# A change to a kernel

A Trainium2 kernel in raw Bass. Each change is traced through the code before it is run; then its result is given, and at the end why.

## The inputs

The reference program's inputs, by name, type and shape:

~~~text
x: float32 [3125, 256]
src: int32 [103125]
dst: int32 [103125]
edge_attr_2: float32 [103125, 2]
edge_type_16: int32 [103125]
L0_gnn_W_forward: float32 [64, 256]
L0_gnn_W_reverse: float32 [64, 256]
L0_gnn_attn_forward: float32 [1, 4, 64]
L1_gnn_W_self: float32 [256, 256]
L1_gnn_W_neigh: float32 [256, 256]
L2_gnn_Wf: float32 [16, 256, 256]
L2_gnn_Wb: float32 [16, 256, 256]
L2_gnn_loop_weight: float32 [256, 256]
L2_gnn_forward_bias: float32 [256]
L2_gnn_backward_bias: float32 [256]
L2_gnn_self_bias: float32 [256]
L3_gnn_W_P_w: float32 [256, 128]
L3_gnn_W_P_b: float32 [128]
L3_gnn_W_pos: float32 [1, 128]
L3_gnn_q1: float32 [128, 128]
L3_gnn_k1: float32 [128, 128]
L3_gnn_v1: float32 [128, 128]
L3_gnn_ln1_s: float32 [128]
L3_gnn_ln1_b: float32 [128]
L3_gnn_q2: float32 [128, 128]
L3_gnn_k2: float32 [128, 128]
L3_gnn_v2: float32 [128, 128]
L3_gnn_ln2_s: float32 [128]
L3_gnn_ln2_b: float32 [128]
L3_gnn_inv_w: float32 [128, 256]
L3_gnn_inv_b: float32 [256]
~~~

## The kernel

This version passes the check below. Parts that the changes do not touch are left out, as marked.

~~~python
import struct
from contextlib import ExitStack
import concourse.bass as bass
from concourse import mybir
def gnn_program(nc, x, src, dst, src_real, etype, attr, wf, wr, wft, wrt, attnt, w_self, w_neigh, rel_f, rel_b, loop_w,
                bias_f, bias_b, bias_self, wp, wp_b, w_pos, q1, k1, v1, ln1_s, ln1_b, q2, k2, v2, ln2_s, ln2_b,
                inv_w, inv_b, out, layers=4):
    f32, i32 = mybir.dt.float32, mybir.dt.int32
    ALU, ACT, AX = mybir.AluOpType, mybir.ActivationFunctionType, mybir.AxisListType
    P = 128
    N, C = 3125, 256
    NP = x.shape[0]
    NB = NP // P
# ... lines 14 to 43 left out
    with ctx:
# ... lines 45 to 49 left out
        def sem(name):
            if name not in sems:
                sems[name] = ctx.enter_context(nc.semaphore(name))
            return sems[name]
        def after(eng, name, value):
            if not (isinstance(value, int) and value <= 0):
                eng.wait_ge(sem(name), value)
# ... lines 57 to 75 left out
        acc = sb("acc", [P, 6600])
# ... lines 77 to 80 left out
        xts = sb("xts", [P, 5, 256])
# ... lines 82 to 84 left out
        ident = sb("ident", [P, P])
# ... lines 86 to 107 left out
        ps = ctx.enter_context(nc.psum_tensor("ps", [P, 8, 512], f32))
# ... lines 109 to 126 left out
        key_i = acc[:, 0:EC].bitcast(i32)
        kb_i = acc[:, EC:2 * EC].bitcast(i32)
        other_i = acc[:, 3 * EC:4 * EC].bitcast(i32)
        etype_i = acc[:, 4 * EC:5 * EC].bitcast(i32)
        prod = acc[:, 5 * EC:6 * EC]
# ... lines 132 to 134 left out
        scratch_gd = [acc[:, i * EC:(i + 1) * EC] for i in (2, 3, 4, 6)]
# ... lines 136 to 164 left out
        tab1 = acc[:, 0:5 * 512]
# ... lines 166 to 189 left out
        decoded.append(xts[:, 1:5, :].rearrange("p a b -> p (a b)")[:, 0:T].bitcast(i32))
# ... lines 191 to 255 left out
        def adder(dve, s, block, n, width, before=None):
            of_tile = tile_blocks(block, n, mybir.EngineType.DVE)
            sums, adds = G // SUMS[s], G // ADDS[s]
            def add(k):
# ... lines 260 to 266 left out
                added = nc.vector.tensor_tensor(acc[:, bass.ds(b * width, width)], acc[:, bass.ds(b * width, width)],
# ... lines 268 to 313 left out
        def dense_act(act, s):
            src_sb, width, _ = DENSE[s]
            def stage_block(it, j):
                nc.scalar.activation(xs[:, j, 0:width], src_sb[:, bass.ds((5 * it + j) * width, width)],
                                     ACT.Copy).then_inc(sem("block_xs"), 1)
            def body(it, more=True):
                for j in range(5):
                    after(act, "block_out", first[s] + 5 * it + j - 4)
                    after(act, "block_tr", first[s] + 5 * it + j + 1)
                    nc.scalar.activation(xts[:, j, 0:width], ps[:, j % 2, 0:width], ACT.Copy)\
# ... lines 324 to 326 left out
                if s == "d0":
                    for j in range(5):
                        after(act, "block_out", first[s] + 5 * it + j + 1)
                        nc.scalar.activation(
                            node_sc[:, bass.ds(5 * it + j, 1), :, :].rearrange("p b w a -> p (b w) a"),
                            ps[:, 2 + j, 0:2 * ROW0].rearrange("p (w c) -> p w c", w=2)[:, :, F0:ROW0], ACT.Copy)\
                            .then_inc(sem("d0_sc"), 1)
                        nc.scalar.activation(tab0[:, bass.ds((5 * it + j) * (2 * ROW0), 2 * ROW0)], ps[:, 2 + j, 0:2 * ROW0],
                                             ACT.Copy).then_inc(sem("block_ev"), 1)
# ... lines 336 to 342 left out
        def dense_pe(pe, s, weights):
            _, width, wide = DENSE[s]
            kin = width // P
            def product(it, j):
                after(pe, "block_xt", first[s] + 5 * it + j + 1)
                after(pe, "block_ev", first[s] + 5 * it + j - 4)
                for k in range(kin):
                    last = nc.tensor.matmul(ps[:, 2 + j, 0:wide], xts[:, j, k * P:(k + 1) * P],
                                            weights[:, k, 0:wide], start=(k == 0), stop=(k == kin - 1))
                last.then_inc(sem("block_out"), 1)
            def body(it):
                for j in range(5):
                    after(pe, "block_xs", first[s] + 5 * it + j + 1)
                    after(pe, "block_xt", first[s] + 5 * it + j - (1 if j else 0))
                    for k in range(kin):
                        last = nc.tensor.transpose(ps[:, j % 2, k * P:(k + 1) * P], xs[:, j, k * P:(k + 1) * P],
                                                   ident[:, :])
# ... lines 360 to 568 left out
        def all_max_dve(dve, name, out, link):
# ... lines 570 to 572 left out
            link(nc.vector.tensor_scalar(small[0:HEADS, 16:16 + HEADS], ident[0:HEADS, 0:HEADS], small[0:HEADS, 8:9], None, ALU.mult))
# ... lines 574 to 576 left out
        def all_max_pe(pe, name):
            pe.wait_ge(sem("all_max"), ALL_MAX[name])
            nc.tensor.transpose(ps[0:HEADS, 7, 0:P], small[:, 0:HEADS], ident[:, :]).then_inc(sem("all_max_rows"), 1)
# ... lines 580 to 584 left out
        def e0_act(act, s):
            def reverse(n, h):
                after(act, of(s, "e0_ms"), n - R + 1)
                after(act, of(s, f"rows_ready{h}"), gathered(s, n, h))
                for k in range(G):
                    last = nc.scalar.activation(lin0[:, h, k, :], rows4[:, h, k, ROW0:2 * ROW0], ACT.Copy,
                                                scale=slots_d[:, bass.ds(n * (G * KD) + (k * KD + 4), 1)])
                last.then_inc(sem(of(s, "e0_reverse")), 1)
            def exponents(n, h):
# ... lines 594 to 598 left out
                for k in range(G):
                    for a in range(HEADS_DVE, HEADS):
                        last = nc.scalar.activation(msgA[:, h, k, a * F0:(a + 1) * F0], ms0[:, h, k, 0:F0], ACT.Copy,
# ... lines 602 to 631 left out
                nc.vector.tensor_tensor(ms0[:, h, :, :], rows4[:, h, :, 0:ROW0], bc(rec[:, :, 3:4], [P, G, ROW0]), ALU.mult)
                add(0)
                after(dve, of(s, "e0_reverse"), n + 1)
                dve.drain()
                nc.vector.tensor_tensor(ms0[:, h, :, :], ms0[:, h, :, :], lin0[:, h, :, :], ALU.add)\
                    .then_inc(sem(of(s, "e0_ms")), 1)
                if s == "e0":
                    nc.vector.tensor_tensor(rec[:, :, 2], rec[:, :, 2], tile_block[:, bass.ds(n * G, G)], ALU.subtract)
                after(dve, of(s, "e0_ms"), n + 1)
                own = ms0[:, h, :, F0:ROW0]
                raw = raw0.rearrange("p (g a) -> p g a", a=HEADS)
                nc.vector.scalar_tensor_tensor(raw, own, 0.2, own, ALU.mult, ALU.max)
                add(1)
                dve.drain()
                nc.vector.tensor_tensor(sc0[:, h, :].rearrange("p (g a) -> p g a", a=HEADS), raw,
                                        bc(shift.unsqueeze(1), [P, G, HEADS]), ALU.subtract).then_inc(sem(of(s, "e0_scores")), 1)
                after(dve, of(s, "group_sum"), n - R + 1)
                places = bc(rec[:, :, 2:3], [P, G, P])
                heres = bc(iota[:, :].unsqueeze(1), [P, G, P])
                nc.vector.tensor_tensor(onehot[:, h, 0:G // 2, :], heres[:, 0:G // 2, :], places[:, 0:G // 2, :], ALU.is_equal)
                add(2)
                nc.vector.tensor_tensor(onehot[:, h, G // 2:G, :], heres[:, G // 2:G, :], places[:, G // 2:G, :], ALU.is_equal)
                if h == R - 1:
                    dve.drain()
                    nc.vector.tensor_tensor(max0[:, :], max0[:, :], sc0.rearrange("p r w -> p (r w)"), ALU.max)
                add(3)
            def finish():
                weighted(NG - 1, (NG - 1) % R)
                add_group(dve, s, block_d, NG - 2, W0D)
                add_group(dve, s, block_d, NG - 1, W0D)
                dve.wait_ge(sem(of(s, "group_added")), NG)
            return step, finish
        CHUNKS = [(0, 2), (2, 5), (5, 10), (10, 15), (15, 20), (20, 25)]
        CHUNK_OF = [c for c, (a, b) in enumerate(CHUNKS) for _ in range(a, b)]
        STARTS = {a: c for c, (a, b) in enumerate(CHUNKS)}
        LASTS = {b - 1: c for c, (a, b) in enumerate(CHUNKS)}
        STRETCH = {"t2": 0, "t3": 1, "t4": 2}
        NORMED = {"t0": 0, "t1": 1, "t2": 2, "t3": 3, "t4": 4, "t5": 0}
        def tr(s, name):
            return ("t5_" if s == "t5" else "t_") + name
        def per_norm(s, value):
            return NB * NORMED[s] + value
        def per_block(s, value):
            return NB * STRETCH[s] + value
        def per_chunk(s, value):
            return len(CHUNKS) * NORMED[s] + value
        def slots_after(lag):
            steps = []
            for m in range(NB):
                steps.append(max(CHUNKS[CHUNK_OF[m]][1] - 1 + lag, steps[-1] + 1 if steps else 0))
            return {step: m for m, step in enumerate(steps)}
        chain = [0]
        def done(ins):
            chain[0] += 1
            ins.then_inc(sem("vector"), 1)
            return chain[0]
        def link(ins):
            nc.vector.wait_ge(sem("vector"), done(ins))
        OUT_BANKS = 6
        def out_bank(m):
            return 2 + m % OUT_BANKS
        def first_norm_dve(dve, o0, den, link):
            for c, (a, b) in enumerate(CHUNKS):
                part, x_part = o0[:, a:b, :], x3[:, a:b, :]
                link(nc.vector.tensor_tensor(part.rearrange("p b (a f) -> p b a f", f=F0), part.rearrange("p b (a f) -> p b a f", f=F0),
                                             bc(den[:, a:b, :].unsqueeze(3), [P, b - a, HEADS, F0]), ALU.mult))
                link(nc.vector.tensor_tensor(x_part, x_part, part, ALU.add))
                stats = [stats_block("t0", m, x_of(m)) for m in range(a, b)]
                if c > 0:
                    scale_chunk(dve, "t0", c - 1)
                for m in range(a, b):
                    mean_block(dve, "t0", m, stats[m - a])
            scale_chunk(dve, "t0", len(CHUNKS) - 1)
        def top_rows_dve(dve):
            ops = [0]
            def step(ins):
                ins.then_inc(sem("d1_top"), 1)
                ops[0] += 1
                return ops[0]
            for i in range(0, NB, 2):
                pair = range(i, min(i + 2, NB))
# ... lines 713 to 719 stand in the diff
                    for m in pair:
                        after(dve, "d1_top", last.get(m, 0))
                        dve.nop(nofuse=True)
                        last[m] = step(nc.vector.max(top8[:, m % 2 * 2 + r % 2, :], left[m]))
                    for m in pair:
                        after(dve, "d1_top", last[m])
                        dve.nop(nofuse=True)
                        last[m] = step(nc.vector.match_replace(work[m], top8[:, m % 2 * 2 + r % 2, :], left[m], LOWEST))
                        left[m] = work[m]
                for m in pair:
                    after(dve, "d1_top", last[m])
                    if m // 5 > 1 and m % 5 < 2:
                        after(dve, f"top_stored{m // 5 % 2}", 16 * (m // 10))
                    nc.vector.scalar_tensor_tensor(tab1[:, m % 10 * C:(m % 10 + 1) * C], left[m], LOWEST,
                                                   ps[:, out_bank(m), C:2 * C], ALU.is_equal, ALU.mult).then_inc(sem("block_ev"), 1)
        def top_rows_act(act):
            def turned(m):
# ... lines 737 to 742 stand in the diff
                for m in range(a, b):
# ... lines 744 to 751 stand in the diff
                after(pe, "d1_xt", m - 1)
                for k in range(2):
                    last = nc.tensor.transpose(ps[:, m % 2, k * P:(k + 1) * P], x_of(m)[:, k * P:(k + 1) * P], ident[:, :])
                last.then_inc(sem("d1_turned"), 1)
            def product(m):
# ... lines 757 to 765 stand in the diff
                    turn(m)
                if m > 0:
                    product(m - 1)
        SLOT2, SLOT3 = slots_after(3), slots_after(2)
        STEPS2, STEPS3 = max(SLOT2) + 4, max(SLOT3) + 4
        def moments_in(store):
            return (store[:, 0:NB * 6].rearrange("p (b w) -> p b w", w=6), store[:, NB * 6:NB * 8].rearrange("p (b w) -> p b w", w=2),
                    store[:, NB * 8:NB * 9], store[:, NB * 9:NB * 10], store[:, NB * 10:NB * 11])
        MOMENTS = {"t0": moments_in(moments), "t1": moments_in(moments), "t2": moments_in(moments), "t3": moments_in(moments), "t4": moments_in(moments), "t5": moments_in(big1)}
        def stats_block(s, m, src):
            stat6, _, _, _, _ = MOMENTS[s]
            return done(nc.vector.bn_stats(stat6[:, m, :], src))
        def mean_block(dve, s, m, stats):
            stat6, mean_var, _, _, _ = MOMENTS[s]
            after(dve, "vector", stats)
            nc.vector.bn_aggr(mean_var[:, m, :], stat6[:, m, :]).then_inc(sem(tr(s, "mean")), 1)
        def root_chunk(act, s, c, eps):
            a, b = CHUNKS[c]
            _, mean_var, std, _, _ = MOMENTS[s]
            after(act, tr(s, "mean"), per_norm(s, b))
            nc.scalar.activation(std[:, a:b], mean_var[:, a:b, 1], ACT.Sqrt, bias=eps).then_inc(sem(tr(s, "root")), 1)
        def scale_chunk(dve, s, c):
            a, b = CHUNKS[c]
            _, mean_var, std, rstd, shifted = MOMENTS[s]
            after(dve, tr(s, "root"), per_chunk(s, c + 1))
            link(nc.vector.reciprocal(rstd[:, a:b], std[:, a:b]))
            nc.vector.scalar_tensor_tensor(shifted[:, a:b], mean_var[:, a:b, 0], -1.0, rstd[:, a:b], ALU.mult, ALU.mult)\
                .then_inc(sem(tr(s, "scale")), 1)
        def norm_block(act, s, m, dst, src):
            _, _, _, rstd, shifted = MOMENTS[s]
            after(act, tr(s, "scale"), per_chunk(s, CHUNK_OF[m] + 1))
            nc.scalar.activation(dst, src, ACT.Identity, bias=shifted[:, m:m + 1], scale=rstd[:, m:m + 1])\
                .then_inc(sem(tr(s, "normed")), 1)
        def x_of(m):
            return x_sb[:, m * C:(m + 1) * C]
        def emb_of(m):
            return emb[:, m * D:(m + 1) * D]
        def kv_of(m):
            return big1[:, m * 2 * D:(m + 1) * 2 * D]
        def q_of(m):
            return q_sb[:, m * D:(m + 1) * D]
        def xt_of(m, k):
            return xts[:, m % 5, k * P:(k + 1) * P]
        def embt_of(m):
            return xs[:, m % 5, 0:P]
        XT_BANK, ET_BANK, Q_BANK, KV_BANK, Y_BANK = [0, 1], [2, 3], [4, 5], [6, 7], [2, 3, 4, 5]
        def kv_act(act, s, m):
            after(act, tr(s, "kv"), per_block(s, m + 1))
            nc.scalar.activation(kv_of(m), ps[:, KV_BANK[m % 2], 0:2 * D], ACT.Copy).then_inc(sem(tr(s, "tabled")), 1)
        def project_pe(pe, s, m, weights):
            after(pe, tr(s, "embt"), per_block(s, m + 1))
            after(pe, tr(s, "q_out"), per_block(s, m - 1))
            nc.tensor.matmul(ps[:, Q_BANK[m % 2], 0:D], embt_of(m), weights[:, 0:D], start=True, stop=True)\
                .then_inc(sem(tr(s, "q")), 1)
            after(pe, tr(s, "tabled"), per_block(s, m - 1))
            nc.tensor.matmul(ps[:, KV_BANK[m % 2], 0:2 * D], embt_of(m), weights[:, D:3 * D], start=True, stop=True)\
                .then_inc(sem(tr(s, "kv")), 1)
        def clear_sums(pool, ready):
            pool.wait_ge(sem(ready), NB)
            pool.memset(acc[:, 0:NB * W3], 0.0).then_inc(sem("acc_zero"), 1)
        UNITS = [tuple(range(m, min(m + 2, NB))) for m in range(0, NB, 2)]
        UNIT_AT = {step: UNITS[m // 2] for step, m in SLOT2.items() if m in (UNITS[m // 2][-1],)}
        TURN_BANK = [5, 6, 7]
        def project_out(dve, q, m, s):
            g = m // 5
            slot = (s * (NB // 5) + g) % 2
            after(dve, "pf_mm", NB * q + m + 1)
            if m % 5 == 0:
                if isinstance(q, int):
                    after(dve, f"pf_stored{slot}", 32 * ((q * (NB // 5) + g) // 2))
                else:
                    after(dve, f"pf_stored{slot}", (q - s) * (16 * (NB // 5)) + 32 * ((s * (NB // 5) + g) // 2))
            nc.vector.tensor_tensor(
                projtab[:, slot, m % 5, :].rearrange("p (r c) -> p r c", r=2),
                ps[:, m % 5, :].rearrange("p (r c) -> p r c", r=2),
                bc(bias[:, 1, :].unsqueeze(1), [P, 2, C]), ALU.add).then_inc(sem("pf_ev"), 1)
        def project_in(pe, q, m, s):
            after(pe, "pf_ev", NB * q + m - 4)
            for k in range(2):
                last = nc.tensor.matmul(ps[:, m % 5, :], xt_all[:, k, m * P:(m + 1) * P], wring[:, s, k, :],
                                        start=(k == 0), stop=(k == 1))
            last.then_inc(sem("pf_mm"), 1)
        def relate_dve(dve):
            a1 = acc[:, 0:NB * C].rearrange("p (b w) -> p b w", w=C)
# ... lines 850 to 853 left out
            for s in range(STEPS2):
                if s < NB:
                    nc.vector.scalar_tensor_tensor(x_of(s), a1[:, s, 0:C], share[:, s:s + 1], x_of(s), ALU.mult, ALU.add)\
                        .then_inc(sem("t1_x"), 1)
                if 0 <= s - 1 < NB:
                    after(dve, "t1_x", s)
                    stats[s - 1] = stats_block("t1", s - 1, x_of(s - 1))
# ... lines 861 to 866 left out
        def relate_act(act):
            def turned(u):
                after(act, "xt_turned", u[-1] + 1)
                nc.scalar.activation(xt_all[:, :, u[0] * P:(u[-1] + 1) * P].rearrange("p k (i n) -> p i k n", n=P),
                                     ps[:, TURN_BANK[u[0] // 2 % 3], 0:len(u) * C].rearrange("p (i k n) -> p i k n", k=2, n=P),
                                     ACT.Copy).then_inc(sem("xt_all"), len(u))
            for s in range(STEPS2):
                if s - 2 in LASTS:
                    root_chunk(act, "t1", LASTS[s - 2], EPS5)
                if s in SLOT2:
                    norm_block(act, "t1", SLOT2[s], x_of(SLOT2[s]), x_of(SLOT2[s]))
                if s - 1 in UNIT_AT:
                    turned(UNIT_AT[s - 1])
        def relate_pe(pe):
            def turn(m):
                after(pe, tr("t1", "normed"), per_norm("t1", m + 1))
                after(pe, "xt_all", m // 2 * 2 - 4)
                for k in range(2):
                    last = nc.tensor.transpose(ps[:, TURN_BANK[m // 2 % 3], (m % 2 * 2 + k) * P:(m % 2 * 2 + k + 1) * P],
                                               x_of(m)[:, k * P:(k + 1) * P], ident[:, :])
# ... lines 887 to 896 left out
        def self_pe(pe, m):
            bank = SELF_BANK
            after(pe, "self_out", m)
            nc.tensor.matmul(ps[:, bank, 0:C], ident[:, :], x_of(m), start=True, stop=False)
# ... lines 901 to 903 left out
        def self_act(act, m):
            after(act, "self_mm", m + 1)
            nc.scalar.activation(x_of(m), ps[:, SELF_BANK, 0:C], ACT.Copy).then_inc(sem("self_out"), 1)
# ... lines 907 to 917 left out
        def enter_dve(dve):
            a2 = acc[:, 0:NB * (C + 1)].rearrange("p (b w) -> p b w", w=C + 1)
# ... lines 920 to 932 left out
            for s in range(STEPS2):
                if s < NB:
                    nc.vector.scalar_tensor_tensor(x_of(s), a2[:, s, 0:C], share[:, s:s + 1], x_of(s), ALU.mult, ALU.add)\
                        .then_inc(sem("t2_x"), 1)
                if 0 <= s - 1 < NB:
                    after(dve, "t2_x", s)
                    stats[s - 1] = stats_block("t2", s - 1, x_of(s - 1))
# ... lines 940 to 947 left out
        def enter_act(act):
            def turned(m):
                after(act, tr("t2", "x_t"), per_block("t2", m + 1))
                after(act, "t2_p", m - 4)
                nc.scalar.activation(xts[:, m % 5, :], ps[:, XT_BANK[m % 2], 0:C], ACT.Copy).then_inc(sem("t2_xt"), 1)
# ... lines 953 to 957 left out
            for s in range(STEPS2):
                if s - 2 in LASTS:
                    root_chunk(act, "t2", LASTS[s - 2], EPS5)
                if s in SLOT2:
                    norm_block(act, "t2", SLOT2[s], x_of(SLOT2[s]), x_of(SLOT2[s]))
# ... lines 963 to 968 left out
        def enter_pe(pe):
            def turn(m):
                after(pe, tr("t2", "normed"), per_norm("t2", m + 1))
                after(pe, "t2_xt", m - 1)
                for k in range(2):
                    last = nc.tensor.transpose(ps[:, XT_BANK[m % 2], k * P:(k + 1) * P], x_of(m)[:, k * P:(k + 1) * P], ident[:, :])
# ... lines 975 to 981 left out
            def project(m):
                after(pe, tr("t2", "embt"), per_block("t2", m + 1))
                after(pe, tr("t2", "q_out"), per_block("t2", m - 1))
                nc.tensor.transpose(ps[:, Q_BANK[m % 2], 0:D], embt_of(m), ident[:, :])
# ... lines 986 to 997 left out
        a3 = acc[:, 0:NB * W3].rearrange("p (b w) -> p b w", w=W3)
# ... lines 999 to 1054 left out
        def turn_emb(pe, s, m):
            after(pe, tr(s, "normed"), per_norm(s, m + 1))
            after(pe, tr(s, "embt"), per_block(s, m - 1))
            nc.tensor.transpose(ps[:, XT_BANK[m % 2], 0:P], emb_of(m), ident[:, :]).then_inc(sem(tr(s, "x_t")), 1)
# ... lines 1059 to 1066 left out
        def leave_dve(dve):
            s = "t4"
            stats, shares = {}, {0: shares_chunk(dve, 0)}
            for n in range(LAST_STEPS):
# ... lines 1071 to 1081 left out
                if n - 3 in SLOT3:
                    after(dve, "t5_x", SLOT3[n - 3] + 1)
                    stats["x", SLOT3[n - 3]] = stats_block("t5", SLOT3[n - 3], x_of(SLOT3[n - 3]))
# ... lines 1085 to 1088 left out
        def leave_act(act):
# ... lines 1090 to 1095 left out
            def summed(m):
                after(act, "t5_y", m + 1)
                nc.scalar.activation(x_of(m), ps[:, Y_BANK[m % 4], 0:C], ACT.Copy).then_inc(sem("t5_x"), 1)
# ... lines 1099 to 1103 left out
            for n in range(LAST_STEPS):
# ... lines 1105 to 1114 left out
                if n in done:
                    norm_block(act, "t5", done[n], x_of(done[n]), x_of(done[n]))
        def leave_pe(pe):
            def result(m):
                after(pe, tr("t4", "embt"), per_block("t4", m + 1))
                after(pe, "t5_x", m - 3)
                nc.tensor.matmul(ps[:, Y_BANK[m % 4], 0:C], ident[:, :], x_of(m), start=True, stop=False)
# ... lines 1122 to 1137 left out
        def att_act(act, s):
            start = NG * ATTENTIONS.index(s)
            def transposed(n, h):
                after(act, "att_tr", start + n + 1)
                nc.scalar.activation(oneT[:, h, :, :], ps[:, h % 2, :].rearrange("p (g e) -> p g e", g=G), ACT.Copy)\
# ... lines 1143 to 1155 left out
        def att_pe(pe, s):
            start = NG * ATTENTIONS.index(s)
            def transposes(n, h):
                after(pe, "tile_onehot", onehots0[s] + n + 1)
                after(pe, "att_oneT", start + n - 1)
                for k in range(G):
                    last = nc.tensor.transpose(ps[:, h % 2, k * P:(k + 1) * P], onehot[:, h, k, :], ident[:, :])
# ... lines 1163 to 1367 left out
        def _(pool):
            pool.iota(iota_i[:, :], [[1, P]], base=0, channel_multiplier=0).then_inc(sem("iota"), 1)
            pool.iota(iota_t_i, [[1, T]], base=0, channel_multiplier=0).then_inc(sem("iota"), 1)
            pool.memset(ident[:, :], 0.0).then_inc(sem("consts"), 1)
# ... lines 1372 to 1375 left out
            pool.affine_select(out=ident[:, :], in_=ident[:, :], compare_op=ALU.not_equal, fill=1.0, base=0,
# ... lines 1377 to 1424 left out
        def _(act):
            act.wait_ge(sem("w0_scores"), 1)
            for k in range(2):
                nc.scalar.activation(wring[:, 0, k, F0:ROW0], ps[:, 2, k * HEADS:(k + 1) * HEADS], ACT.Copy)
                last = nc.scalar.activation(wring[:, 0, k, ROW0 + F0:2 * ROW0], ps[:, 2, (2 + k) * HEADS:(3 + k) * HEADS], ACT.Copy)
# ... lines 1430 to 1441 left out
            if layers > 2:
                relate_act(act)
                def pb_xt(m, q):
                    if q == PAIRS // 2:
                        after(act, "pb_mm", m * PAIRS)
                        nc.scalar.activation(xts[:, 0, :].rearrange("p (k n) -> p k n", k=2), xt_all[:, :, bass.ds(m * P, P)],
                                             ACT.Copy).then_inc(sem("pb_xt"), 1)
                groups_beside(act, lambda n, h: None, pb_xt)
                act.wait_ge(sem("loop_loaded"), 16 * 3)
                nc.scalar.activation(w_loop, w_loop, ACT.Copy, scale=2.0).then_inc(sem("loop_twice"), 1)
# ... lines 1452 to 1462 left out
        def _(dve):
# ... lines 1464 to 1480 left out
            link(nc.vector.tensor_reduce(falls[:, 0:1], prod[:, 0:EC - 1], AX.X, ALU.max))
            link(nc.vector.tensor_tensor(falls[:, 0:1], falls[:, 0:1], falls[:, 1:2], ALU.add))
            for b in range(BINS):
                count_bin(dve, b)
            dve.wait_ge(sem("gd_count"), BINS)
            dve.wait_ge(sem("gs_filled"), 16)
            link(nc.vector.tensor_copy(iota_t, iota_t_i))
            sort_tiles(dve, link)
            both = attr_sb.rearrange("p (f w) -> p w f", w=2)
            link(nc.vector.tensor_reduce(small[:, 0:2], both, AX.X, ALU.max))
            link(nc.vector.tensor_reduce(small[:, 2:4], both, AX.X, ALU.min))
            dve.sem_inc(sem("attr_ranged"), 1)
            dve.wait_ge(sem("sort_blocks"), 1)
            link(nc.vector.tensor_copy(unsorted[:, 0:1], ps[0:1, 0, FALLS:FALLS + 1]))
            link(nc.vector.tensor_scalar(in_order[:, 0:1], ps[0:1, 0, FALLS:FALLS + 1], 0.0, None, ALU.is_equal))
            first_f = rows[0:1, :, :].rearrange("p a b -> p (a b)")[:, 2 * EC:2 * EC + T]
            for half in range(2):
                link(nc.vector.tensor_scalar(first_f[:, half * (T // 2):(half + 1) * (T // 2)], ps[0:1, 6 + half, 0:T // 2],
                                             float(-OFF), in_order[:, 0:1], ALU.add, ALU.mult))
            link(nc.vector.scalar_tensor_tensor(first_f, iota_t[0:1, :], float(P), first_f, ALU.mult, ALU.add))
            link(nc.vector.tensor_scalar(tile_first, first_f, float(OFF), None, ALU.add))
            dve.sem_inc(sem("gd_known"), 1)
            blocks_of_tiles(dve, link)
            ranking = nc.vector.value_load(unsorted[0:1, 0:1])
            with dve.If(ranking != 0):
                with dve.Fori(0, BINS) as b:
                    rank_bin(dve, b, sem("gd_rank"))
                nc.vector.tensor_copy(row_d, scratch_gd[3]).then_inc(sem("gd_rows"), 1)
                dve.wait_ge(sem("gd_rows"), 1)
            link(nc.vector.tensor_scalar(small[:, 2:4], small[:, 2:4], -1.0, None, ALU.mult))
            all_max_dve(dve, "ranges", ranges, link)
            link(nc.vector.tensor_scalar(low, ranges, -1.0, None, ALU.mult))
            dve.wait_ge(sem("gd_recorded"), 16)
            dve.wait_ge(sem("gd_scattered"), 1)
            dve.wait_ge(sem("d0_sc"), NB)
            part = [small[:, 32 + 100 * w:32 + 100 * w + NB * HEADS].rearrange("p (b a) -> p b a", a=HEADS) for w in range(2)]
            for w in range(2):
                f_or_r = node_sc[:, :, w, :]
                link(nc.vector.tensor_scalar(part[w], f_or_r, ranges[:, w:w + 1], None, ALU.mult))
                link(nc.vector.scalar_tensor_tensor(part[w], f_or_r, low[:, 2 + w:3 + w], part[w], ALU.mult, ALU.max))
            link(nc.vector.tensor_tensor(part[0], part[0], part[1], ALU.add))
            link(nc.vector.tensor_reduce(small[:, 0:HEADS], part[0].rearrange("p b a -> p a b"), AX.X, ALU.max))
            link(nc.vector.scalar_tensor_tensor(small[:, 0:HEADS], small[:, 0:HEADS], 0.2, small[:, 0:HEADS], ALU.mult, ALU.max))
            all_max_dve(dve, "bound", shift, link)
            link(nc.vector.memset(max0[:, :], LOWEST))
            link(nc.vector.memset(acc[:, :], 0.0))
            dve.wait_ge(sem("table_stored"), TABLE_STORED["d0"])
            link(nc.vector.memset(msgA[:, :, :, W0:W0D], 1.0))
            step, finish = e0_dve(dve, "e0")
            groups(dve, step)
            finish()
            link(nc.vector.tensor_reduce(small[:, 0:HEADS], max0[:, :].rearrange("p (g a) -> p a g", a=HEADS), AX.X, ALU.max))
            all_max_dve(dve, "top", under, link)
            link(nc.vector.tensor_reduce(small[:, 8:9], under, AX.X, ALU.min))
            link(nc.vector.tensor_scalar(again[0:1, 0:1], small[0:1, 8:9], -FAR, None, ALU.is_lt))
            dve.sem_inc(sem("e0_known"), 1)
            once_more = nc.vector.value_load(again[0:1, 0:1])
            with dve.If(once_more != 0):
                nc.vector.memset(acc[:, :], 0.0).then_inc(sem("again_ready"), 1)
                nc.vector.tensor_tensor(shift, shift, under, ALU.add).then_inc(sem("again_ready"), 1)
                dve.wait_ge(sem("again_ready"), 2)
                nc.vector.memset(under, 0.0).then_inc(sem("again_ready"), 1)
                dve.wait_ge(sem("again_ready"), 3)
                step, finish = e0_dve(dve, AGAIN)
                groups(dve, step)
                finish()
            dve.sem_inc(sem("e0_under"), 1)
            dve.sem_inc(sem("e0_done"), 1)
            a0 = acc[:, 0:NB * W0D].rearrange("p (b w) -> p b w", w=W0D)
            den = small[:, 128:128 + NB * HEADS].rearrange("p (b a) -> p b a", a=HEADS)
            dve.wait_ge(sem("e0_eps"), 1)
            link(nc.vector.tensor_scalar(eps0, eps0, 1e-10, None, ALU.mult))
            link(nc.vector.tensor_tensor(den, a0[:, :, HEADS * F0:W0], bc(eps0.unsqueeze(1), [P, NB, HEADS]), ALU.add))
            link(nc.vector.reciprocal(den, den))
            o0 = a0[:, :, 0:HEADS * F0]
            first_norm_dve(dve, o0, den, link)
            deg = small[:, 128:128 + NB]
            link(nc.vector.tensor_copy(deg.unsqueeze(2), a0[:, :, W0:W0D]))
            if layers > 1:
                top_rows_dve(dve)
# ... lines 1561 to 1569 stand in the diff
                def group(n, h, begin=plain, end=plain):
                    next_one_hot(dve, "e1", slots_d, KD, n + AHEAD)
                    add = adder(dve, "e1", block_d, n, C)
                    begin(n)
                    for k in range(G - 1):
                        add(k)
                    end(n)
                    add(G - 1)
                for n in range(AHEAD):
                    next_one_hot(dve, "e1", slots_d, KD, n)
                for n in range(R):
                    group(n, n)
                for i in range(SORT_IT):
                    for h in range(R):
                        if h < 3:
                            group(i * R + (R + h), h, lambda n: top_of(dve, h), lambda n: less_top(dve, h))
                        else:
                            group(i * R + (R + h), h)
                            dve.drain()
                            nc.vector.tensor_copy(kept[:, bass.ds(i * 24, 24)].rearrange("p (r w) -> p r w", r=3), top8[:, 0:3, :])
                n = R * (SORT_IT + 1)
                dve.drain()
                group(n, n % R)
                pure_chunks(dve, link)
                group(n + 1, (n + 1) % R)
                mixed_chunks(dve, link)
                n += 2
                for k in range(NSG // 8):
                    group(n, n % R, lambda n: top_of(dve, 0), lambda n: less_top(dve, 0))
                    nc.vector.tensor_copy(singles[:, k * 8:k * 8 + 8], top8[:, 0, :])
                    n += 1
                dve.drain()
                while n + 2 < COUNTED:
                    group(n, n % R)
                    n += 1
                group(n, n % R)
                single_bins(dve, link)
                group(n + 1, (n + 1) % R)
                count_codes(dve, bin_c, eq_c, cnt_c, NCH, link)
                group(n + 2, (n + 2) % R)
                count_codes(dve, bin_s, eq_s, cnt_s, NSG, link)
                link(nc.vector.scalar_tensor_tensor(cnt[:, 0:NB], cnt_c[:, 0:NB], float(CHUNK), cnt_s[:, 0:NB], ALU.mult, ALU.add))
                dve.sem_inc(sem("sort_counted"), 1)
                assert n + 2 == COUNTED
                for m in range(COUNTED + 1, COUNTED + 4):
                    group(m, m % R)
                code_tables(dve, link)
                group(COUNTED + 4, (COUNTED + 4) % R)
                group(COUNTED + 5, (COUNTED + 5) % R)
                dve.wait_ge(sem("sort_tends"), 2)
                link(nc.vector.tensor_tensor(tend[0:NB, 1:2], tend[0:NB, 0:1], ps[0:NB, 6, 0:1], ALU.add))
                nc.vector.tensor_scalar(ge_s[0:NB - 1, :], iota_t[0:NB - 1, :], tend[0:NB - 1, 1:2], None, ALU.is_ge)\
                    .then_inc(sem("sort_ge"), 1)
                group(COUNTED + 6, (COUNTED + 6) % R)
                dve.wait_ge(sem("gs_trash"), 2)
                code_rows(dve, bin_c, eq_c, tab_c, upto, look_c, pos_c, junk_c, to_c, NCH, link)
                dve.sem_inc(sem("gs_rows"), 1)
                group(COUNTED + 7, (COUNTED + 7) % R)
                code_rows(dve, bin_s, eq_s, tab_s, iota[:, 0:NSG], look_s, pos_s, junk_s, to_s, NSG, link)
                dve.sem_inc(sem("gs_rows"), 1)
                group(COUNTED + 8, (COUNTED + 8) % R)
                dve.wait_ge(sem("sort_blocks"), 3)
                for half in range(2):
                    link(nc.vector.tensor_copy(block_s[0:1, half * (T // 2):(half + 1) * (T // 2)], ps[0:1, 6 + half, 0:T // 2]))
                rest = -(-(COUNTED + 9) // R)
                for m in range(COUNTED + 9, rest * R):
                    group(m, m % R)
                for i in range(rest, NG // R):
                    for h in range(R):
                        group(i * R + h, h)
                dve.wait_ge(sem("group_added"), adds0["e1"] + NG)
            def mean_add(a, dg):
                link(nc.vector.tensor_scalar(small[:, 160:160 + NB], dg, 1.0, None, ALU.max))
                link(nc.vector.reciprocal(small[:, 160:160 + NB], small[:, 160:160 + NB]))
                link(nc.vector.tensor_tensor(a, a, bc(small[:, 160:160 + NB].unsqueeze(2), [P, NB, C]), ALU.mult))
                link(nc.vector.tensor_tensor(x3, x3, a, ALU.add))
            if layers > 2:
                dve.wait_ge(sem("pf_bias"), 16)
                relate_dve(dve)
                def pairs(q, s):
# ... lines 1650 to 1656 left out
                link(nc.vector.memset(acc[:, :], 0.0))
# ... lines 1658 to 1686 left out
                mean_add(acc[:, 0:NB * C].rearrange("p (b w) -> p b w", w=C), deg)
                link(nc.vector.memset(acc[:, :], 0.0))
# ... lines 1689 to 1707 left out
        def _(pe):
# ... lines 1709 to 1754 left out
            if layers > 2:
# ... lines 1756 to 1766 left out
                for k in range(-(-T // P)):
                    wide = min(P, T - k * P)
                    last = nc.tensor.transpose(ps[:, 5 + k // 4, k % 4 * P:k % 4 * P + wide], codes_t[0:wide, k, :],
                                               ident[0:wide, 0:wide])
                last.then_inc(sem("codes_turned"), 1)
                def pb(m, q):
# ... lines 1773 to 1779 left out
                    for k in range(2):
                        last = nc.tensor.matmul(ps[:, 4 + q % 4, :], xts[:, 0, k * P:(k + 1) * P], rel_res[2 * q + k],
# ... lines 1782 to 1838 left out
~~~

## The check

Each version is built for the chip and then run in the instruction-level simulator with its race detector on. The run must end, and the outputs must be finite and agree with the reference within bounds. A version can fail by a data race, a semaphore race, a deadlock, NaN or inf, wrong values, a read of memory that it has not written, or a refusal by the build. The simulator fills memory that was never written with NaN and refuses most reads of bytes that still belong to an earlier tile. The race detector takes semaphore waits and drains, with what follows from them, as order. Queue order serves between TensorE's matmuls and transposes, except in the row-tile case below; on another engine it does not order a compute instruction's write after an earlier compute instruction's read, whatever the distance. It also counts as data races, when nothing orders them, two engines on one PSUM bank and 32-partition quadrant, reads included; two matmuls from different row tiles of one tiling mode into one bank and quadrant; and two Pool instructions in which different Q7 cores both read or both write the same 16 partitions, the cores being counted from each operand's start partition. A wait on an engine's compute instruction covers its earlier compute instructions. Most reads of SBUF or PSUM bytes last written under another tensor's name are refused, padding included.

## Change 1, to the kernel above

~~~diff
--- before.py
+++ after.py
@@ -713,7 +713,6 @@
                 left, last = {}, {}
                 for m in pair:
                     after(dve, "d1_out", m + 1)
-                    nc.vector.tensor_tensor(x_of(m), x_of(m), ps[:, out_bank(m), 0:C], ALU.add)
                     left[m] = ps[:, out_bank(m), C:2 * C]
                 for r in range(MAXK // 8):
                     work = {m: msg[:, (m % 2 * 2 + r % 2) * C:(m % 2 * 2 + r % 2 + 1) * C] for m in pair}
@@ -737,6 +736,9 @@
                 after(act, "d1_turned", m + 1)
                 after(act, "d1_out", m - 4)
                 nc.scalar.activation(xts[:, m % 5, :], ps[:, m % 2, 0:C], ACT.Copy).then_inc(sem("d1_xt"), 1)
+            def kept_x(m):
+                after(act, "d1_out", m + 1)
+                nc.scalar.activation(x_of(m), ps[:, out_bank(m), 0:C], ACT.Copy).then_inc(sem("d1_kept"), 1)
             ahead = {1: (0, 1), 2: (2, 3), 3: (4,)}
             for c, (a, b) in enumerate(CHUNKS):
                 root_chunk(act, "t0", c, EPS5)
@@ -744,8 +746,12 @@
                     norm_block(act, "t0", m, x_of(m), x_of(m))
                 for m in ahead.get(c, ()):
                     turned(m)
+            kept_x(0)
             for m in range(5, NB):
                 turned(m)
+                kept_x(m - 4)
+            for m in range(NB - 4, NB):
+                kept_x(m)
         def top_rows_pe(pe):
             def turn(m):
                 after(pe, tr("t0", "normed"), per_norm("t0", m + 1))
@@ -757,9 +763,13 @@
                 after(pe, "d1_xt", m + 1)
                 if m >= OUT_BANKS:
                     after(pe, "block_ev", first["d1"] + m - OUT_BANKS + 1)
+                    after(pe, "d1_kept", m - OUT_BANKS + 1)
                 for k in range(2):
                     last = nc.tensor.matmul(ps[:, out_bank(m), :], xts[:, m % 5, k * P:(k + 1) * P], wring[:, 0, k, :],
-                                            start=(k == 0), stop=(k == 1))
+                                            start=(k == 0), stop=False)
+                for k in range(2):
+                    last = nc.tensor.matmul(ps[:, out_bank(m), k * P:(k + 1) * P], xts[:, m % 5, k * P:(k + 1) * P], ident[:, :],
+                                            start=False, stop=(k == 1))
                 last.then_inc(sem("d1_out"), 1)
             for m in range(NB + 1):
                 if m < NB:
@@ -1561,9 +1571,11 @@
                 dve.wait_ge(sem("block_ev"), first["d1"] + NB)
                 nc.vector.memset(rows[:, :, C:C + 1], 1.0).then_inc(sem("ones_col"), 1)
                 link(nc.vector.tensor_copy(here_sum, iota[:, :]))
+                dve.wait_ge(sem("d1_kept"), NB)
+                link(nc.vector.memset(acc[:, 10 * C:6600], 0.0))
                 for h in range(2):
                     dve.wait_ge(sem(f"top_stored{h}"), TOP_STORED[h])
-                link(nc.vector.memset(acc[:, :], 0.0))
+                link(nc.vector.memset(acc[:, 0:10 * C], 0.0))
                 pack_codes(dve, link)
                 def plain(n):
                     return None
~~~

### Trace

1. The hunks in order.
   - Hunk 1 (`top_rows_dve`): removes the DVE add of `ps[:, out_bank(m), 0:C]` into `x_of(m)`.
   - Hunk 2 (`top_rows_act`): adds `kept_x(m)`, an ACT copy of `ps[:, out_bank(m), 0:C]` to `x_of(m)`, which waits on `d1_out` and increments the new semaphore `d1_kept`.
   - Hunk 3: calls `kept_x(0)`, then `kept_x(m - 4)` after each `turned(m)` for m = 5 to NB-1, then the last four.
   - Hunk 4 (`top_rows_pe`): `product` waits on `d1_kept`, the wide matmuls lose their stop, and two matmuls against `ident` accumulate into columns 0:128 and 128:256 of the same bank.
   - Hunk 5 (DVE, before `pack_codes`): waits `d1_kept` for NB and splits the `acc` memset at column 10 * C = 2560.

2. Removed add. `after(dve, "d1_out", m + 1)` remains in front of `left[m] = ps[:, out_bank(m), C:2 * C]`, so no wait was removed with it. DVE still reads columns 256:512 of bank 2 + m % 6, starting with `nc.vector.max(..., left[m])`.

3. Arithmetic of the new sum. Is x really added? `xts[:, m % 5, k * P:(k + 1) * P]` holds the transposed block: features of half k on partitions, nodes along the free axis. The matmul gives lhsT.T @ ident, which is x for node rows and the 128 features of half k, in columns k * 128 onward. For k = 0 and k = 1 this is x[:, 0:256], the operand of the removed add. The first wide matmul has `start=True` and covers all 512 columns of the bank. The Trainium skill's PSUM page says such a matmul clears the bits of that bank and sets those of its output columns, and later matmuls without the flag add. So the sum has the intended value.

4. Operands. `xts` and `ident` are in SBUF, 128 partitions each, and the output is PSUM f32 inside one bank. ACT reads PSUM and writes `x_of(m)` in SBUF, which is legal. `ident` is the operand of `turn` already, so it was written before these matmuls.

5. Do overwrites of `x_of(m)` race with `turn(m)` or the norm? PE runs `turn(m)` before `product(m)`, and the increment on the last ident matmul covers earlier PE work. `kept_x(m)` waits for `d1_out` m + 1, so the transpose has read the block. The norm's write precedes the PE wait on `normed`, so the chain through PE orders the two ACT writes as well. The DVE statistics precede `scale`, on which the norm waited.

6. Can the new wait close a cycle? First trips: PE does turn(0), turn(1), product(0), and so on; ACT turns 0 to 4 during chunks 1 to 3, finishes chunks 4 and 5, then reaches `kept_x(0)`, needing `d1_out` 1. That needs only `d1_xt` 1. Middle trip, ACT m = 12: `turned(12)` needs `d1_turned` 13 and `d1_out` 8, then `kept_x(8)` needs `d1_out` 9. PE reaches turn(12) after product(10); product(10) needs `d1_kept` 5, that is `kept_x(4)`, issued after `turned(8)`. All lie behind. Last trip, NB = 25: product(24) needs `d1_kept` 19, or `kept_x(18)`, issued after `turned(22)`; `kept_x(21)` to `kept_x(24)` then wait for 22 to 25. No cycle is formed, and the value 25 that DVE awaits is reached.

7. Reuse of the banks by PE. `product(6)` writes bank 2 again. It waits `block_ev` `first["d1"]` + 1, so DVE's final read for m = 0 is over, and `d1_kept` 1, so ACT's read is over. Both readers are fenced against the next write.

8. Are the two readers fenced against each other? Take m = 0. When product(0) completes, `d1_out` becomes 1.
   - DVE passes `after(dve, "d1_out", 1)` and, once the pair's second block has `d1_out` 2, runs `nc.vector.max(top8..., ps[:, 2, C:2C])`, `match_replace` from that bank, and finally `scalar_tensor_tensor(tab1..., ps[:, out_bank(m), C:2 * C], ...)`.
   - ACT passes `after(act, "d1_out", 1)` and runs `nc.scalar.activation(x_of(0), ps[:, 2, 0:C], ACT.Copy)`.
   Both cover 128 partitions of bank 2. The columns are disjoint, but the Trainium skill's PSUM page says two engines on one bank and quadrant collide whatever the columns, ScalarE read against VectorE read included, and the check counts such a pair as a data race.

9. Does some other wait order them? For DVE first, ACT would need `block_ev` of block m, or a later DVE increment. `kept_x(m)` follows `turned(m + 4)`, whose waits are `d1_turned` and `d1_out`; the latter reaches block_ev only through product(m), which waited for block m - 6. So DVE's work on block m is not covered. For ACT first, DVE would need `d1_kept` m + 1. In `top_rows_dve` the waits are `d1_out`, `d1_top` and `top_stored`; the pair's `d1_out` m + 2 rests on product(m + 1), which waited only for `d1_kept` m - 4. The `d1_kept` NB wait comes after the whole loop. No order in either direction, for all 25 blocks.

10. Remaining hunk. `tab1` is columns 0:2560 of `acc`, exactly 10 * C. Clearing 2560:6600 early touches no column that the stores read, and 0:2560 is still cleared after both `top_stored` waits. The earlier `deg` read of `acc` is linked. The full range is covered, so this split closes.

11. Weighing. Values, deadlock, legality and the `acc` split hold. The unordered pair of step 8 exists on every schedule, beginning with block 0 on bank 2: ACT's copy of columns 0:256 against DVE's reads of columns 256:512. The forecast is a data race by PSUM bank conflict.

Verdict before the run: it fails with a data race (chance of passing: 4 in 100).

### Result

The version failed with a data race.

~~~text
PsumBankConflict: PSUM bank conflict (core 0): DVE READ(ps) and the earlier Activation READ(ps) both use PSUM bank 2, partitions 0-31, and nothing orders them: the earlier instruction is Activation instruction #2846 and engine DVE is only synchronized with Activation instructions through #2840.
Prior Instruction I-38669 : ACT Activation wait:S[d1_out]>=1 out=[dt.float32@x_sb_set:[[6400, 128], [1, 256]]] in=[dt.float32@ps_set+1024:[[4096, 128], [1, 256]], 0, 1, 0] func=ActivationFunctionType.Copy  update:S[d1_kept]++1
Current Instruction I-66247 : DVE Max out=[dt.float32@top8_set:[[32, 128], [1, 8]]] in=[dt.float32@ps_set+1280:[[4096, 128], [1, 256]]]  update:S[d1_top]++1
~~~

## Trying a fix

Steps 8 and 9 found it: Activation #2846 (I-38669) is `kept_x(0)` reading bank 2 at byte 1024, while DVE I-66247 is block 0's `max` at byte 1280; DVE knows Activation only through #2840. DVE must wait for `d1_kept` m + 1, in every block.

~~~diff
--- before.py
+++ after.py
@@ -714,4 +714,5 @@
                 for m in pair:
                     after(dve, "d1_out", m + 1)
+                    after(dve, "d1_kept", m + 1)
                     left[m] = ps[:, out_bank(m), C:2 * C]
                 for r in range(MAXK // 8):
~~~

Every DVE read of a block now follows ACT's copy, and `block_ev` then covers both readers. The risk is a cycle: `kept_x(m)` follows `turned(m + 4)`, whose transpose follows `product(m + 2)`, which needs DVE's block m - 4; that pair needs copies only through m - 3. The index falls, so no cycle forms. Left-out readers of `x_of` or `acc`, and the unset stop on the upper columns, remain smaller risks. Chance of passing: 87 in 100.

The patched version passed the check.

The run confirms that the race is gone and the loop ends; no chip ran it. The added wait cures the fault and gives up ACT's copy overlapping DVE's reads of that block. The cause's "at byte 1024" and "at byte 1280" are wrong: the offsets count fp32 elements, 512 to a bank. The forecast's "`kept_x(m)` follows `turned(m + 4)`" fails for the last four copies, harmlessly. The `acc` split was not tested alone.

## Why change 1 failed

The rule comes from the check and from the PSUM page of the Trainium skill: two engines on one bank and quadrant need an order between them, reads included, whichever columns they touch. Before the change DVE alone read these banks in this stage, since the removed add took the first half on the same engine.

The results on a chip are at risk whenever the two reads overlap: the page measured ScalarE-read against VectorE-read raising `PSUM_COLLISION`, with colliding readers mostly getting wrong data. Whether they overlap in this kernel was not run.

The trace in hindsight. Steps 8 and 9 decided it. Step 9 is inexact in its indices, though its conclusion holds: `kept_x(21)` to `kept_x(24)` have no `turned(m + 4)` before them, and where there is one, its `d1_turned` wait reaches `turn(m + 4)`, which PE issues after `product(m + 2)`. DVE's blocks through m - 4 are then covered, not only those through m - 6; block m still is not. The `d1_out` wait of `turned(m + 4)` is for m and reaches `product(m - 1)`; it is the own wait of `kept_x(m)` that reaches `product(m)`. In the other direction `product(m + 1)` also waits for `d1_xt` m + 2, which from m = 4 on covers the copies through `kept_x(m - 4)`, still not `kept_x(m)`.

That all 25 blocks were exposed follows from the code; the message names one. The patched version keeps the ident matmuls in `product` and the copies in `kept_x`, so in the simulator the sum of step 3 stands. It also keeps every wait of the failing version and adds one, and it ran to its end, which supports step 6's finding of no cycle.

In the patched version PE's `d1_kept` wait is implied by `block_ev`, because DVE raises that count for a block only after its wait for the copy. DVE's later wait for `d1_kept` NB is implied as well.

To carry over. When a change moves one of a PSUM bank's accesses, read or write, to a second engine, check that waits, direct or through a chain, put one access after the other's completion; a shared wait on the producer, or disjoint columns, does not separate ScalarE and VectorE in one bank and quadrant.
